# Swapping the softplus rounding step and the delta-times-u product between GpSimd and VectorE in the selective-scan phase

A Trainium2 kernel in raw Bass, reviewed for correctness before it was run.

## The reference

~~~python
import numpy as np
import jax
import jax.numpy as jnp
def _softmax(x, axis=-1):
    return jax.nn.softmax(x, axis=axis)
def _gelu(x):
    return jax.nn.gelu(x, approximate=True)
def _silu(x):
    return jax.nn.silu(x)
def _sigmoid(x):
    return jax.nn.sigmoid(x)
def _layernorm(x, axis=-1, eps=1e-5):
    m = jnp.mean(x, axis=axis, keepdims=True)
    v = jnp.var(x, axis=axis, keepdims=True)
    return (x - m) / jnp.sqrt(v + eps)
def _scatter_add(tgt, idx, src, axis=0):
    return tgt.at[idx].add(src)
def _segment_sum(src, seg, n):
    return jax.ops.segment_sum(src, seg, n)
kernel_name = 'mk_conv_preact_d2_conv_nchw96_61ad1a'
def setup_inputs(seed: int = 0):
    np.random.seed(seed)
    _w = jnp.asarray
    def _rec_inputs():
        import jax
        import jax.numpy as jnp
        _gk = jax.random.key(seed)
        x = -0.0008768 + 1.001 * jax.random.normal(jax.random.fold_in(_gk, 1), (2, 96, 96, 96), jnp.float32)
        return x
    x = _rec_inputs()
    def _L0_conv_setup():
        import jax, jax.numpy as jnp
        import numpy as np
        C_IN = 96
        D2 = 2 * C_IN
        D4 = 4 * D2
        N = 16
        DR = 6
        B, H, W = (2, 96, 96)
        def _selective_scan(u, delta, A, Bm, Cm, Dv):
            b, L, d4 = u.shape
            n = A.shape[1]
            def step(h, inps):
                u_t, dt, B_t, C_t = inps
                dA = jnp.exp(dt[:, :, None] * A)
                h = dA * h + (dt * u_t)[:, :, None] * B_t[:, None, :]
                y = jnp.einsum('bdn,bn->bd', h, C_t) + Dv * u_t
                return (h, y)
            h0 = jnp.zeros((b, d4, n), u.dtype)
            xs = (jnp.swapaxes(u, 0, 1), jnp.swapaxes(delta, 0, 1), jnp.swapaxes(Bm, 0, 1), jnp.swapaxes(Cm, 0, 1))
            _, ys = jax.lax.scan(step, h0, xs)
            return jnp.swapaxes(ys, 0, 1)
        key = jax.random.key(seed)
        ks = jax.random.split(key, 8)
        g = lambda k, shape, s: jax.random.normal(k, shape, jnp.float32) * s
        return {'x': jax.random.normal(ks[0], (B, C_IN, H, W), jnp.float32), 'W_in': g(ks[1], (C_IN, 2 * D2), 0.05), 'b_in': jnp.zeros((2 * D2,), jnp.float32), 'w_dw': g(ks[2], (D2, 1, 3, 3), 0.1), 'b_dw': jnp.zeros((D2,), jnp.float32), 'A_log': jnp.log(jnp.tile(jnp.arange(1.0, N + 1.0, dtype=jnp.float32), (D4, 1))), 'Dp': jnp.ones((D4,), jnp.float32), 'W_x': g(ks[3], (D4, DR + 2 * N), 0.05), 'W_delta': g(ks[4], (DR, D4), 0.1), 'b_delta': g(ks[5], (D4,), 0.1), 'ln_g': jnp.ones((D2,), jnp.float32), 'ln_b': jnp.zeros((D2,), jnp.float32), 'W_out': g(ks[6], (D2, C_IN), 0.05)}
    _L0_conv_all = _L0_conv_setup()
    _L0_conv_in = {k: v for k, v in _L0_conv_all.items() if k in ('W_in', 'b_in', 'w_dw', 'b_dw', 'A_log', 'Dp', 'W_x', 'W_delta', 'b_delta', 'ln_g', 'ln_b', 'W_out', )}
    del _L0_conv_all
    def _L1_conv_setup():
        import jax, jax.numpy as jnp
        import numpy as np
        IN_CH = 96
        OUT_CH = 96
        LATENT = 256
        BATCH, H, W = (2, 128, 128)
        def _linear(x, w, b):
            return x @ w.T + b
        def _s6(x, xw, xb, bcw, bcb, dw, db, yw, yb):
            u = _linear(x, xw, xb)
            bc = _linear(x, bcw, bcb)
            delta = _linear(x, dw, db)
            Bm, Cm = jnp.split(bc, 2, axis=-1)
            A_bar = jnp.exp(-jax.nn.softplus(delta))
            B_bar = (1.0 - A_bar) * Bm
            elems = (A_bar, B_bar * u)
            def combine(c1, c2):
                a1, b1 = c1
                a2, b2 = c2
                return (a1 * a2, a2 * b1 + b2)
            _, h = jax.lax.associative_scan(combine, elems, axis=1)
            y = Cm * h
            return _linear(y, yw, yb)
        key = jax.random.key(seed)
        ks = jax.random.split(key, 16)
        s = 0.02
        inp = {'x': jax.random.normal(ks[0], (BATCH, IN_CH, H, W), jnp.float32), 'xw': jax.random.normal(ks[1], (LATENT, IN_CH), jnp.float32) * s, 'xb': jnp.zeros((LATENT,), jnp.float32), 'bcw': jax.random.normal(ks[2], (2 * LATENT, IN_CH), jnp.float32) * s, 'bcb': jnp.zeros((2 * LATENT,), jnp.float32), 'dw': jax.random.normal(ks[3], (LATENT, IN_CH), jnp.float32) * s, 'db': jnp.zeros((LATENT,), jnp.float32), 'yw': jax.random.normal(ks[4], (LATENT, LATENT), jnp.float32) * s, 'yb': jnp.zeros((LATENT,), jnp.float32), 'mw': jax.random.normal(ks[5], (LATENT, 4 * LATENT), jnp.float32) * s, 'mb': jnp.zeros((LATENT,), jnp.float32), 'gw': jax.random.normal(ks[6], (LATENT, 4 * LATENT), jnp.float32) * s, 'gb': jnp.zeros((LATENT,), jnp.float32), 'ow': jax.random.normal(ks[7], (OUT_CH, LATENT), jnp.float32) * s, 'ob': jnp.zeros((OUT_CH,), jnp.float32)}
        return inp
    _L1_conv_all = _L1_conv_setup()
    _L1_conv_in = {k: v for k, v in _L1_conv_all.items() if k in ('xw', 'xb', 'bcw', 'bcb', 'dw', 'db', 'yw', 'yb', 'mw', 'mb', 'gw', 'gb', 'ow', 'ob', )}
    del _L1_conv_all
    return {
        "x": x,
        "L0_conv_W_in": _L0_conv_in["W_in"],
        "L0_conv_b_in": _L0_conv_in["b_in"],
        "L0_conv_w_dw": _L0_conv_in["w_dw"],
        "L0_conv_b_dw": _L0_conv_in["b_dw"],
        "L0_conv_A_log": _L0_conv_in["A_log"],
        "L0_conv_Dp": _L0_conv_in["Dp"],
        "L0_conv_W_x": _L0_conv_in["W_x"],
        "L0_conv_W_delta": _L0_conv_in["W_delta"],
        "L0_conv_b_delta": _L0_conv_in["b_delta"],
        "L0_conv_ln_g": _L0_conv_in["ln_g"],
        "L0_conv_ln_b": _L0_conv_in["ln_b"],
        "L0_conv_W_out": _L0_conv_in["W_out"],
        "L1_conv_xw": _L1_conv_in["xw"],
        "L1_conv_xb": _L1_conv_in["xb"],
        "L1_conv_bcw": _L1_conv_in["bcw"],
        "L1_conv_bcb": _L1_conv_in["bcb"],
        "L1_conv_dw": _L1_conv_in["dw"],
        "L1_conv_db": _L1_conv_in["db"],
        "L1_conv_yw": _L1_conv_in["yw"],
        "L1_conv_yb": _L1_conv_in["yb"],
        "L1_conv_mw": _L1_conv_in["mw"],
        "L1_conv_mb": _L1_conv_in["mb"],
        "L1_conv_gw": _L1_conv_in["gw"],
        "L1_conv_gb": _L1_conv_in["gb"],
        "L1_conv_ow": _L1_conv_in["ow"],
        "L1_conv_ob": _L1_conv_in["ob"],
    }
def reference(x, L0_conv_W_in, L0_conv_b_in, L0_conv_w_dw, L0_conv_b_dw, L0_conv_A_log, L0_conv_Dp, L0_conv_W_x, L0_conv_W_delta, L0_conv_b_delta, L0_conv_ln_g, L0_conv_ln_b, L0_conv_W_out, L1_conv_xw, L1_conv_xb, L1_conv_bcw, L1_conv_bcb, L1_conv_dw, L1_conv_db, L1_conv_yw, L1_conv_yb, L1_conv_mw, L1_conv_mb, L1_conv_gw, L1_conv_gb, L1_conv_ow, L1_conv_ob):
    import jax
    import jax.numpy as jnp
    def _L0_conv_ref(x, W_in, b_in, w_dw, b_dw, A_log, Dp, W_x, W_delta, b_delta, ln_g, ln_b, W_out):
        import jax, jax.numpy as jnp
        import numpy as np
        C_IN = 96
        D2 = 2 * C_IN
        D4 = 4 * D2
        N = 16
        DR = 6
        B, H, W = (2, 96, 96)
        def _selective_scan(u, delta, A, Bm, Cm, Dv):
            b, L, d4 = u.shape
            n = A.shape[1]
            def step(h, inps):
                u_t, dt, B_t, C_t = inps
                dA = jnp.exp(dt[:, :, None] * A)
                h = dA * h + (dt * u_t)[:, :, None] * B_t[:, None, :]
                y = jnp.einsum('bdn,bn->bd', h, C_t) + Dv * u_t
                return (h, y)
            h0 = jnp.zeros((b, d4, n), u.dtype)
            xs = (jnp.swapaxes(u, 0, 1), jnp.swapaxes(delta, 0, 1), jnp.swapaxes(Bm, 0, 1), jnp.swapaxes(Cm, 0, 1))
            _, ys = jax.lax.scan(step, h0, xs)
            return jnp.swapaxes(ys, 0, 1)
        b, c, Hh, Ww = x.shape
        d = W_in.shape[1] // 2
        xz = jnp.einsum('bchw,ce->bhwe', x, W_in) + b_in
        xx, z = jnp.split(xz, 2, axis=-1)
        xc = jnp.transpose(xx, (0, 3, 1, 2))
        xc = jax.lax.conv_general_dilated(xc, w_dw, (1, 1), 'SAME', feature_group_count=d, dimension_numbers=('NCHW', 'OIHW', 'NCHW')) + b_dw[None, :, None, None]
        xc = jax.nn.silu(xc)
        L = Hh * Ww
        flat = xc.reshape(b, d, L)
        flipped = xc[:, :, ::-1, ::-1].reshape(b, d, L)
        xl = jnp.swapaxes(jnp.concatenate([flat, flat, flipped, flipped], axis=1), 1, 2)
        A = -jnp.exp(A_log)
        x_dbl = xl @ W_x
        dr, n = (W_delta.shape[0], A.shape[1])
        dt_r = x_dbl[..., :dr]
        Bm = x_dbl[..., dr:dr + n]
        Cm = x_dbl[..., dr + n:]
        delta = jax.nn.softplus(dt_r @ W_delta + b_delta)
        y = _selective_scan(xl, delta, A, Bm, Cm, Dp)
        y = jnp.transpose(y.reshape(b, L, 4, d), (0, 2, 3, 1))
        y1 = y[:, 0].reshape(b, d, Hh, Ww)
        y2 = y[:, 1].reshape(b, d, Hh, Ww)
        y3 = y[:, 2].reshape(b, d, Hh, Ww)[:, :, ::-1, ::-1]
        y4 = y[:, 3].reshape(b, d, Hh, Ww)[:, :, ::-1, ::-1]
        yh = jnp.transpose(y1 + y2 + y3 + y4, (0, 2, 3, 1))
        mu = yh.mean(-1, keepdims=True)
        var = ((yh - mu) ** 2).mean(-1, keepdims=True)
        yn = (yh - mu) * jax.lax.rsqrt(var + 1e-05) * ln_g + ln_b
        out = yn * jax.nn.silu(z) @ W_out
        return jnp.transpose(out, (0, 3, 1, 2))
    def _L1_conv_ref(x, xw, xb, bcw, bcb, dw, db, yw, yb, mw, mb, gw, gb, ow, ob):
        import jax, jax.numpy as jnp
        import numpy as np
        IN_CH = 96
        OUT_CH = 96
        LATENT = 256
        BATCH, H, W = (2, 128, 128)
        def _linear(x, w, b):
            return x @ w.T + b
        def _s6(x, xw, xb, bcw, bcb, dw, db, yw, yb):
            u = _linear(x, xw, xb)
            bc = _linear(x, bcw, bcb)
            delta = _linear(x, dw, db)
            Bm, Cm = jnp.split(bc, 2, axis=-1)
            A_bar = jnp.exp(-jax.nn.softplus(delta))
            B_bar = (1.0 - A_bar) * Bm
            elems = (A_bar, B_bar * u)
            def combine(c1, c2):
                a1, b1 = c1
                a2, b2 = c2
                return (a1 * a2, a2 * b1 + b2)
            _, h = jax.lax.associative_scan(combine, elems, axis=1)
            y = Cm * h
            return _linear(y, yw, yb)
        B, C, Hh, Ww = x.shape
        s1 = x.transpose(0, 2, 3, 1).reshape(B, Hh * Ww, C)
        s2 = x.transpose(0, 3, 2, 1).reshape(B, Ww * Hh, C)
        s3 = s1[:, ::-1, :]
        s4 = s2[:, ::-1, :]
        p = (xw, xb, bcw, bcb, dw, db, yw, yb)
        y1 = _s6(s1, *p)
        y2 = _s6(s2, *p)
        y3 = _s6(s3, *p)
        y4 = _s6(s4, *p)
        y_cat = jnp.concatenate([y1, y2, y3, y4], axis=-1)
        y_merged = _linear(y_cat, mw, mb)
        gate = jax.nn.sigmoid(_linear(y_cat, gw, gb))
        out = _linear(y_merged * gate, ow, ob)
        return out.reshape(B, Hh, Ww, -1).transpose(0, 3, 1, 2)
    def _gn(v, G=32, eps=1e-5):
        B_, C_, H_, W_ = v.shape
        g = v.reshape(B_, G, C_ // G, H_, W_)
        m = jnp.mean(g, axis=(2, 3, 4), keepdims=True)
        s = jnp.var(g, axis=(2, 3, 4), keepdims=True)
        return ((g - m) / jnp.sqrt(s + eps)).reshape(v.shape)
    def _ln_c(v, eps=1e-6):
        m = jnp.mean(v, axis=1, keepdims=True)
        s = jnp.var(v, axis=1, keepdims=True)
        return (v - m) / jnp.sqrt(s + eps)
    def _ln_t(v, eps=1e-5):
        m = jnp.mean(v, axis=-1, keepdims=True)
        s = jnp.var(v, axis=-1, keepdims=True)
        return (v - m) / jnp.sqrt(s + eps)
    def _to_tokens(v):
        B_, C_, H_, W_ = v.shape
        return v.reshape(B_, C_, H_ * W_).transpose(0, 2, 1)
    def _from_tokens(t, like):
        B_, C_, H_, W_ = like.shape
        return t.transpose(0, 2, 1).reshape(B_, C_, H_, W_)
    x = x + _L0_conv_ref(_gn(x), L0_conv_W_in, L0_conv_b_in, L0_conv_w_dw, L0_conv_b_dw, L0_conv_A_log, L0_conv_Dp, L0_conv_W_x, L0_conv_W_delta, L0_conv_b_delta, L0_conv_ln_g, L0_conv_ln_b, L0_conv_W_out)
    x = x + _L1_conv_ref(_gn(x), L1_conv_xw, L1_conv_xb, L1_conv_bcw, L1_conv_bcb, L1_conv_dw, L1_conv_db, L1_conv_yw, L1_conv_yb, L1_conv_mw, L1_conv_mb, L1_conv_gw, L1_conv_gb, L1_conv_ow, L1_conv_ob)
    return x
_drawn_inputs = setup_inputs
def setup_inputs(seed=0):
    import zlib
    import numpy as np
    out = dict(_drawn_inputs(seed))
    spreads = {'L0_conv_b_in': (0.0, 0.1),
     'L0_conv_b_dw': (0.0, 0.1),
     'L0_conv_Dp': (1.0, 0.6),
     'L0_conv_ln_g': (1.0, 0.2),
     'L0_conv_ln_b': (0.0, 0.448),
     'L1_conv_xb': (0.0, 0.8),
     'L1_conv_bcb': (0.0, 0.8),
     'L1_conv_db': (0.0, 0.8),
     'L1_conv_yb': (0.0, 0.8),
     'L1_conv_mb': (0.0, 2.0),
     'L1_conv_gb': (0.0, 0.8),
     'L1_conv_ob': (0.0, 0.8)}
    factors = {'L0_conv_A_log': 8.0,
     'L0_conv_W_x': 8.0,
     'L0_conv_W_delta': 8.0,
     'L0_conv_b_delta': 8.0,
     'L1_conv_xw': 8.0,
     'L1_conv_bcw': 8.0,
     'L1_conv_dw': 8.0,
     'L1_conv_yw': 8.0,
     'L1_conv_mw': 5.833,
     'L1_conv_gw': 8.0,
     'L1_conv_ow': 2.69}
    for name, (base, spread) in spreads.items():
        noise = np.random.default_rng([zlib.crc32(name.encode()), seed]).standard_normal(out[name].shape)
        drawn = base * np.exp(spread * noise) if base else spread * noise
        out[name] = jnp.asarray(drawn.astype(out[name].dtype))
    for name, factor in factors.items():
        out[name] = (out[name] * factor).astype(out[name].dtype)
    return out
~~~

## The kernel before

This version passed the check below.

Parts that the change does not touch are left out, as marked.

~~~python
from contextlib import ExitStack
import concourse.bass as bass
from concourse import mybir
F32 = mybir.dt.float32
ALU = mybir.AluOpType
ACT = mybir.ActivationFunctionType
B, C, H, W = 2, 96, 96, 96
L = H * W
D = 192
N = 16
KT = 4 * D // 128
T = 512
NCH = L // T
TB = T // 128
KP = 4
R4 = 4 * W
NR = L // R4
PW = W + 2
XC = 80
DTR, B0, C0 = 6, 32, 64
LAT = 256
RB = 2 * R4
NB = L // RB
PB = NR + NB
S_XA, S_XD = 2, 4
S_DL, S_SP = 4, 6
S_CT, S_EV = 11, 13
NPASS = 4
EPS = 1e-5
K_ID, K_SEL, K_GM, K_MEAN = 0, 128, 192, 288
K_EPS = 416
K_END = 417
def vmamba_then_s6(nc, x, win, wdw, v192, wxp, alog, dp, wdel, wout, w1, b1, yw, yb, wt, bm, ow, ob, const, inner, out):
    ctx = ExitStack()
    with ctx:
        def sb(name, shape):
            return ctx.enter_context(nc.sbuf_tensor(name, shape, F32))
        def sem(name):
            return ctx.enter_context(nc.semaphore(name))
        u_d = nc.dram_tensor("u_d", [D, L], F32).ap()
        bc_d = nc.dram_tensor("bc_d", [2, N, 2, T], F32).ap()
        yf_d = nc.dram_tensor("yf_d", [D, L], F32).ap()
        yb_d = nc.dram_tensor("yb_d", [D, L], F32).ap()
        yc_d = nc.dram_tensor("yc_d", [4, LAT, L], F32).ap()
        mf_d = nc.dram_tensor("mf_d", [128, 8 * 2 * LAT], F32).ap()
# ... lines 46 to 73 left out
        AR = 44000
# ... lines 75 to 124 left out
        bank = [ctx.enter_context(nc.psum_tensor(f"bank{i}", [128, T], F32)) for i in range(8)]
        Y, DB, WB = bank[0:3], bank[3:6], bank[6:8]
# ... lines 127 to 156 left out
        NW = 22
        NBAR = 5
        OY = 3 * NCH
# ... lines 160 to 172 left out
        def _(sp):
# ... lines 174 to 194 left out
            with sp.Fori(0, B) as b:
# ... lines 196 to 216 left out
                def load_u(c, m):
                    sp.wait_ge(s_du, KT * m + 1)
                    alone(sp)
                    fwd, bwd = bass.ds(c * T, T), bass.ds(L - T - c * T, T)
                    sp.dma_start(uu[:, 0, :], u_d[0:128, fwd]).then_inc(s_u, 16)
                    sp.dma_start(uu[0:64, 1, :], u_d[128:D, fwd]).then_inc(s_u, 16)
                    sp.dma_start(uu[64:128, 1, :], u_d[128:D, fwd]).then_inc(s_u, 16)
                    sp.dma_start(uu[:, 2, :], u_d[0:128, bwd]).then_inc(s_u, 16)
                    sp.dma_start(uu[0:64, 3, :], u_d[128:D, bwd]).then_inc(s_u, 16)
                    sp.dma_start(uu[64:128, 3, :], u_d[128:D, bwd]).then_inc(s_u, 16)
                def store_c(m, q):
                    sp.wait_ge(s_xd, m + 1)
# ... lines 229 to 231 left out
                def store_y(c, m):
# ... lines 233 to 238 left out
                    sp.dma_start(yb_d[128:D, bwd], ys[64:128, 2, :]).then_inc(s_yst, 16)
                def spread_c(m, q, first, last):
                    alone(sp)
                    with sp.Fori(first, last) as p2:
                        for par in range(2):
                            p = p2 * 2 + par
                            pair = m * (N // 2) + p
                            sp.wait_ge(s_hc, 6 * pair + 1)
                            alone(sp)
                            sp.wait_ge(s_db, 4 * pair + 1)
                            alone(sp)
                            sp.dma_start(cb[:, par, :, :, :], bc_d[q, bass.ds(p * 2, 2), :, :].unsqueeze(0)
                                         .broadcast_to([128, 2, 2, T])).then_inc(s_cb[par], 16)
                def chunk(c, q, first, last):
                    m = b * NCH + c
                    sp.wait_ge(s_cst, 32 * (m + 1) + 1)
                    alone(sp)
                    spread_c(m, q, 0, 1)
                    if not last:
                        load_u(c + 1, m + 1)
                    if not first:
                        store_y(c - 1, m - 1)
                    spread_c(m, q, 1, 2)
                    if not last:
                        store_c(m + 1, 1 - q)
                    spread_c(m, q, 2, 4)
                load_u(0, b * NCH)
                store_c(b * NCH, 0)
                chunk(0, 0, True, False)
                with sp.Fori(0, (NCH - 2) // 2) as cp:
                    chunk(cp * 2 + 1, 1, False, False)
                    chunk(cp * 2 + 2, 0, False, False)
                chunk(NCH - 1, 1, False, True)
                store_y(NCH - 1, b * NCH + NCH - 1)
                sp.wait_ge(s_yst, (b + 1) * NCH * 64 + 1)
# ... lines 274 to 290 left out
                            for q in range(2):
                                r = r2 * 2 + q
                                i = (b * NPASS + o) * PB + back * NR + r
                                sp.wait_ge(s_ly, i + 3)
                                alone(sp)
                                sp.dma_start(yc_d[order + 2 * back, ct * 128:ct * 128 + 128, bass.ds(r * len_, len_)],
                                             l_y[:, q, 0:len_]).then_inc(s_lst[q], 16)
                for q in range(2):
                    sp.wait_ge(s_lst[q], (b + 1) * NPASS * PB * 8 + 1)
                    alone(sp)
                alone(sp)
                barrier(sp, b * NBAR + 4)
                sp.dma_start(m_f.rearrange("p k m -> p (k m)"), mf_d).then_inc(s_mfi, 16)
                with sp.Fori(0, NCH // 2) as c2:
                    for q in range(2):
                        c = c2 * 2 + q
                        m = b * NCH + c
                        sp.wait_ge(s_mp, 4 * (m + 1))
                        alone(sp)
                        sp.dma_start(m_y[:, q, :, :], yc_d.rearrange("d (k p) l -> p (d k) l", p=128)[:, :, bass.ds(c * T, T)]) \
                            .then_inc(s_ml[q], 16)
                barrier(sp, b * NBAR + 5)
            sp.wait_ge(s_mst, B * NCH * 16 + 1)
            alone(sp)
        @block.gpsimd
        def _(pool):
            pool.sem_inc(s_pp, 1)
            pool.sem_inc(s_hc, 7)
            pool.sem_inc(s_ly, 2)
            barrier(pool, 0)
            with pool.Fori(0, B) as b:
                pool.memset(p_xp, 0.0).then_inc(s_zero, 1)
                barrier(pool, b * NBAR + 1)
                def rest(m, k):
                    i = m * KT + k
                    pool.wait_ge(s_e, i + 2)
                    pool.wait_ge(s_dt, i + 1)
                    pool.tensor_scalar(qq, ee[:, k % 2, :], 1.0, -1.0, ALU.add, ALU.add).then_inc(s_q1, 1)
                def times_c(g, par, slot, piece):
                    cc = cb[:, slot, par, 1, :]
                    pool.wait_ge(s_ha, g + 3)
                    pool.tensor_tensor(hs[:, par, 0, :], hs[:, par, 0, :], cc, ALU.mult).then_inc(s_hc, 1)
                    if piece:
                        rest(*piece)
                    pool.wait_ge(s_scan, g * KT + 4 + KT)
                    pool.wait_ge(s_ns, g + 1)
                    pool.tensor_tensor(hs[:, par, 1, :], h[:, par, 2, :], h[:, par, 3, :], ALU.add).then_inc(s_hb, 1)
                    pool.wait_ge(s_hb, g + 1)
                    pool.tensor_tensor(hs[:, par, 1, :], hs[:, par, 1, :], cc, ALU.mult).then_inc(s_hc, 1)
                    pool.wait_ge(s_scan, g * KT + 6 + KT)
                    pool.tensor_tensor(hs[:, par, 2:4, :], h[:, par, 4:6, :], cc.unsqueeze(1).broadcast_to([128, 2, T]),
                                       ALU.mult).then_inc(s_hc, 1)
                def states(c, p4, piece_of):
                    for slot in range(2):
                        for j in range(2):
                            m = b * NCH + c
                            if j == 0:
                                pool.wait_ge(s_cb[slot], (m * (N // 4) + p4 + 1) * 16)
                            times_c(m * N + p4 * 4 + slot * 2 + j, j, slot, piece_of(slot * 2 + j))
                def chunk(c, last):
                    m1 = b * NCH + c + 1
                    nothing = lambda r: None
                    states(c, 0, nothing)
                    for p4 in range(1, 3):
                        k0 = p4 * 4 - S_SP
                        states(c, p4, nothing if last else lambda r: (m1, k0 + r) if 0 <= k0 + r < KT else None)
                    states(c, 3, nothing)
                for k in range(KT):
                    rest(b * NCH, k)
                with pool.Fori(0, NCH - 1) as c:
                    chunk(c, False)
                with pool.Fori(NCH - 1, NCH) as c:
                    with pool.Fori(0, N // 4) as p4:
                        states(c, p4, lambda r: None)
                barrier(pool, b * NBAR + 2)
                with pool.Fori(0, NCH // 2) as c2:
                    for q in range(2):
                        m = (b * (NCH // 2) + c2) * 2 + q
                        pool.wait_ge(s_pa, 2 * (m + 1) + 1)
                        pool.tensor_tensor(o_n[:, q, 0, :], o_n[:, q, 0, :], o_s[:, q, 0, :], ALU.mult).then_inc(s_pp, 1)
                        pool.tensor_tensor(o_n[0:64, q, 1, :], o_n[0:64, q, 1, :], o_s[0:64, q, 1, :], ALU.mult) \
                            .then_inc(s_pp, 1)
                barrier(pool, b * NBAR + 3)
                for o in range(NPASS):
                    def output(i, turns, q, n_, c_):
                        pool.wait_ge(s_lst[q], 16 * turns + 1)
                        pool.wait_ge(s_lh, i + 1 + 1)
                        pool.tensor_tensor(l_y[:, q, 0:n_], l_h[:, q, 0:n_], c_, ALU.mult).then_inc(s_ly, 1)
                    with pool.Fori(0, NR // 2) as r2:
                        for q in range(2):
                            r = r2 * 2 + q
                            pool.wait_ge(s_lc, (b * NPASS + o) * NR + r + 3)
                            output((b * NPASS + o) * PB + r, (b * NPASS + o) * (PB // 2) + r2, q, R4, l_c[:, bass.ds(r * R4, R4)])
                    for r in range(NB):
                        output((b * NPASS + o) * PB + NR + r, (b * NPASS + o) * (PB // 2) + (NR + r) // 2, r % 2, RB, backward(l_c, r))
                barrier(pool, b * NBAR + 4)
                barrier(pool, b * NBAR + 5)
        @block.scalar
        def _(act):
            for ahead in (s_pq, s_pa, s_mst, s_ev, s_pe, s_psi, s_pr):
                act.sem_inc(ahead, 1)
            act.sem_inc(s_us, 6)
            act.sem_inc(s_lc, 2)
            act.sem_inc(s_mg, 2)
            act.wait_ge(s_w, 16 * (NW + 1))
            act.activation(aneg[:, :], aneg[:, :], ACT.Exp).then_inc(s_e, 1)
            barrier(act, 0)
            def group_std(i):
                act.wait_ge(s_gp, 2 * i + 2)
                act.activation(gn[:, 5:6], WB[0][0:C, 1:2], ACT.Sqrt, bias=eps[0:C, :]).then_inc(s_gs, 1)
            with act.Fori(0, B) as b:
# ... lines 402 to 418 left out
                def softplus(m, k):
                    i = m * KT + k
                    act.wait_ge(s_dl, i + 1)
                    act.wait_ge(s_dt, (i - 1 if k >= 2 else m * KT) + 1)
                    act.activation(ee[:, k % 2, :], WB[k % 2][:, :], ACT.Abs).then_inc(s_abs, 1)
                    act.wait_ge(s_abs, i + 1)
                    act.activation(ee[:, k % 2, :], ee[:, k % 2, :], ACT.Exp, scale=-1.0).then_inc(s_e, 1)
                    act.wait_ge(s_e, i + 2)
                    act.activation(ll[:, k % 2, :], ee[:, k % 2, :], ACT.Ln, bias=1.0).then_inc(s_ln, 1)
                def stage_c(m, q, ks):
                    for k in ks:
                        act.wait_ge(s_ct, m * KP + k + 2)
                        act.copy(duT[:, q, :, k * 128:(k + 1) * 128], WB[k % 2][:, :].rearrange("p (b d) -> p b d", b=TB)) \
                            .then_inc(s_ev, 1)
                def state(c, q, n, par, piece=None):
                    g = (b * NCH + c) * N + n
                    act.wait_ge(s_d, (g + 1) * KP)
                    for t in range(TB):
                        last_z = act.activation(z[:, par, t, :], duT[:, q, t, :], ACT.Copy, scale=bt[:, q, t, bass.ds(n, 1)])
                    last_z.then_inc(s_z, 1)
                    for k in range(KT):
                        act.wait_ge(s_scan, g * KT + k + 1)
                        act.activation(dA[:, k, :], dt[:, q, k, :], ACT.Exp,
                                       scale=aneg[:, bass.ds(n * KT + k, 1)]).then_inc(s_exp, 1)
                        if k == 2 and piece:
                            softplus(*piece)
                def chunk(c, q, last):
                    m = b * NCH + c
                    act.wait_ge(s_ev, KP * (m + 1) + 1)
                    act.wait_ge(s_bt, m + 1)
                    act.wait_ge(s_dt, KT * (m + 1) + 1)
                    if last:
                        with act.Fori(0, N // 2) as p:
                            for par in range(2):
                                state(c, q, p * 2 + par, par)
                        return
                    with act.Fori(0, 2) as p:
                        for par in range(2):
                            state(c, q, p * 2 + par, par)
                    for n in range(4, N):
                        k = n - S_SP
                        state(c, q, n, n % 2, (m + 1, k) if 0 <= k < KT else None)
                        if n == S_XD:
                            stage_a(m + 1)
                        if n == S_SP - 1:
                            copy_bt(m + 1, 1 - q)
                        if n >= S_EV and 2 * (n - S_EV) < KP:
# ... lines 466 to 546 left out
        def _(dve):
            for ahead in (s_du, s_dt, s_pt, s_lh, s_yev, s_pc, s_mx, s_px):
                dve.sem_inc(ahead, 1)
            dve.sem_inc(s_scan, KT)
# ... lines 551 to 557 left out
            dve.wait_ge(s_w, 16 * (NW + 1))
            dve.tensor_tensor(wx[:, 0, 0:4:2, :], wx[:, 0, 0:4:2, :], wx[:, 1, 0:4:2, :], ALU.add)
            dve.tensor_tensor(wx[0:64, 0, 1:4:2, :], wx[0:64, 0, 1:4:2, :], wx[0:64, 1, 1:4:2, :], ALU.add)
            dve.tensor_tensor(dps[:, :, 0:2], dps[:, :, 0:2], dps[:, :, 2:4], ALU.add)
            dve.drain()
            dve.tensor_tensor(dsum[:, :], dps[:, :, 0], dps[:, :, 1], ALU.add)
            dve.wait_ge(s_e, 1)
            dve.tensor_scalar(aneg[:, :], aneg[:, :], -1.0, None, ALU.mult)
            for i in range(8):
                dve.wait_ge(s_ms, i + 1)
                dve.tensor_copy(s_mf[:, i, :], bank[i][:, :]).then_inc(s_mc, 1)
            dve.wait_ge(s_ms, 9)
            dve.tensor_tensor(bmf[:, :], bank[0][:, 0:4], bmt[:, :], ALU.add)
            barrier(dve, 0)
            def group_norm(i):
# ... lines 573 to 577 left out
                dve.tensor_tensor(gn[:, 1:2], mv[:, 0:1], gn[:, 0:1], ALU.subtract)
                dve.drain()
                dve.scalar_tensor_tensor(gn[:, 2:3], gn[:, 1:2], gn[:, 1:2], mv[:, 1:2], ALU.mult, ALU.add) \
                    .then_inc(s_gq, 1)
                dve.wait_ge(s_gs, i + 1)
                dve.reciprocal(gn[:, 3:4], gn[:, 5:6])
                dve.drain()
                dve.scalar_tensor_tensor(gn[:, 4:5], gn[:, 0:1], -1.0, gn[:, 3:4], ALU.mult, ALU.mult)
                dve.drain()
            with dve.Fori(0, B) as b:
                dve.wait_ge(s_xin, 32 * b + 16)
                for c in range(NCH):
                    dve.bn_stats(bnst[:, 6 * c:6 * c + 6], xr[:, c * T:(c + 1) * T])
                group_norm(b * 2)
                dve.tensor_scalar(wzs[:, :], wz[:, :], gn[:, 3:4], None, ALU.mult).then_inc(s_zw, 1)
                dve.wait_ge(s_bzp, b + 1)
                dve.tensor_tensor(bzs[:, 0:1], WB[1][:, 0:1], vec[:, 0:1], ALU.add)
                dve.tensor_tensor(bzs[0:64, 1:2], WB[1][0:64, 1:2], vec[0:64, 1:2], ALU.add)
                dve.wait_ge(s_cw, 32 * (b + 1))
                dve.tensor_tensor(p_wa, p_wa, p_wi.unsqueeze(1).broadcast_to([C + 1, 9, D]), ALU.mult).then_inc(s_wa, 1)
                dve.memset(p_wb[:, 9:12, 0:64], 0.0).then_inc(s_wb, 1)
                dve.memset(p_wb[:, 0:3, 64:128], 0.0).then_inc(s_wb, 1)
                dve.wait_ge(s_wa, b + 1)
                dve.tensor_copy(p_wb[:, 0:9, 0:64], p_wa[:, :, 128:D]).then_inc(s_wb, 1)
                dve.tensor_copy(p_wb[:, 3:12, 64:128], p_wa[:, :, 128:D]).then_inc(s_wb, 1)
                dve.wait_ge(s_zero, b + 1)
                dve.tensor_scalar(p_xp[0:C, 1:H + 1, 1:W + 1], xr.rearrange("c (h w) -> c h w", w=W), gn[:, 3:4],
                                  gn[:, 4:5], ALU.mult, ALU.add).then_inc(s_xp, 1)
                barrier(dve, b * NBAR + 1)
                dve.memset(xd[64:96, :], 0.0)
                dve.memset(xd[96:97, :], 1.0)
                dve.memset(carry[:, :, :], 0.0).then_inc(s_c0, 1)
                dve.wait_ge(s_c0, b + 1)
                def u_of(k):
                    return (uu[:, 0, :], uu[:, 0, :], uu[:, 2, ::-1], uu[:, 2, ::-1], uu[:, 1, :], uu[:, 3, ::-1])[k]
                def softplus(m, q, k):
                    i = m * KT + k
                    dve.wait_ge(s_q1, i + 1)
                    dve.tensor_tensor(qq, ee[:, k % 2, :], qq, ALU.subtract).then_inc(s_q2, 1)
                    dve.wait_ge(s_ln, i + 1)
                    dve.scalar_tensor_tensor(ll[:, k % 2, :], WB[k % 2][:, :], 0.0, ll[:, k % 2, :], ALU.max, ALU.add) \
                        .then_inc(s_m, 1)
                    dve.wait_ge(s_q2, i + 1)
                    dve.wait_ge(s_m, i + 1)
                    dve.tensor_tensor(dt[:, q, k, :], ll[:, k % 2, :], qq, ALU.add).then_inc(s_dt, 1)
                    dve.wait_ge(s_dt, i + 1 + 1)
                    if k == 0:
                        dve.wait_ge(s_ct, KP * m + 1)
                    dve.tensor_tensor(du[:, k, :] if k < KP else dud[:, q, k - KP, :], dt[:, q, k, :], u_of(k),
                                      ALU.mult).then_inc(s_du, 1)
                def scans(c, q, p4, r):
                    n, par, slot = p4 * 4 + r, r % 2, r // 2
                    g = (b * NCH + c) * N + n
                    def times_b(k):
                        i = k - KP
                        dve.wait_ge(s_scan, (g + 1) * KT + k - 2)
                        dve.tensor_tensor(DB[k % 3][:, :], dud[:, q, i, :], cb[:, slot, par, 0, :], ALU.mult) \
                            .then_inc(s_db, 1)
                    def scan(k):
                        if k == 0:
                            dve.wait_ge(s_ha, g + 1)
                        elif k % 2 == 0:
                            dve.wait_ge(s_hc, 3 * g + 2 + k // 2)
                        dve.wait_ge(s_exp, g * KT + k + 1)
                        if k < KP:
                            dve.wait_ge(s_d, (g + 2) * KP + k + 1)
                        else:
                            dve.wait_ge(s_db, g * (KT - KP) + k - KP + 6)
                        dve.tensor_tensor_scan(h[:, par, k, :], dA[:, k, :], DB[k % 3][:, :],
                                               carry[:, bass.ds(n, 1), k], ALU.mult, ALU.add).then_inc(s_scan, 1)
                    dve.wait_ge(s_car, g + 1)
                    scan(0)
                    scan(1)
                    scan(2)
                    if par == 0:
                        dve.wait_ge(s_cb[slot], ((b * NCH + c) * (N // 4) + p4 + 1) * 16)
                    times_b(4)
                    dve.wait_ge(s_ns, g + 1)
                    dve.wait_ge(s_scan, g * KT + 2 + KT)
                    dve.tensor_tensor(hs[:, par, 0, :], h[:, par, 0, :], h[:, par, 1, :], ALU.add).then_inc(s_ha, 1)
                    times_b(5)
                    scan(3)
                    scan(4)
# ... lines 661 to 663 left out
                    dve.tensor_copy(carry[:, bass.ds(n, 1), :].rearrange("p o k -> p (o k)"),
                                    h[:, par, :, T - 1]).then_inc(s_car, 1)
                def copy_y(m):
                    dve.wait_ge(s_ns, N * (m + 1) + 2)
# ... lines 668 to 671 left out
                    dve.tensor_copy(ys[64:128, 2, ::-1], Y[2][64:128, :]).then_inc(s_yev, 1)
                def chunk(c, q, first, last):
                    m = b * NCH + c
                    scans(c, q, 0, 0)
                    if not first:
                        copy_y(m - 1)
                    if last:
                        for r in range(1, 4):
                            scans(c, q, 0, r)
                        with dve.Fori(1, 4) as p4:
                            for r in range(4):
                                scans(c, q, p4, r)
                        return
                    for n in range(1, 12):
                        scans(c, q, n // 4, n % 4)
                        if 0 <= n - S_SP < KT:
                            softplus(m + 1, 1 - q, n - S_SP)
                    with dve.Fori(3, 4) as p4:
                        for r in range(4):
                            scans(c, q, p4, r)
                for k in range(KT):
                    softplus(b * NCH, 0, k)
                chunk(0, 0, True, False)
                with dve.Fori(0, (NCH - 2) // 2) as cp:
                    chunk(cp * 2 + 1, 1, False, False)
                    chunk(cp * 2 + 2, 0, False, False)
                chunk(NCH - 1, 1, False, True)
                copy_y(b * NCH + NCH - 1)
                barrier(dve, b * NBAR + 2)
                dve.wait_ge(s_xin, 32 * b + 32)
                alone(dve)
                with dve.Fori(0, NCH // 2) as c2:
                    m0 = b * NCH + c2 * 2
                    both = ((0, 128), (1, 64))
                    for q in range(2):
                        dve.wait_ge(s_pl[q], 96 * (b * (NCH // 2) + c2 + 1))
                        dve.wait_ge(s_pa, 2 * m0 + 1)
                        for j, n_ in both:
                            dve.scalar_tensor_tensor(o_g[0:n_, q, j, :], o_in[0:n_, q, 0, j, :], dsum[0:n_, j:j + 1],
                                                     o_in[0:n_, q, 1, j, :], ALU.mult, ALU.add).then_inc(s_p1, 1)
                    for q in range(2):
                        dve.wait_ge(s_p1, 2 * (m0 + q + 1))
                        for j, n_ in both:
                            dve.tensor_tensor(o_g[0:n_, q, j, :], o_g[0:n_, q, j, :], o_in[0:n_, q, 2, j, :], ALU.add) \
                                .then_inc(s_pg, 1)
                    for q in range(2):
# ... lines 718 to 722 left out
                    for q in range(2):
                        dve.wait_ge(s_pr, m0 + q + 2)
                        for j, n_ in both:
                            dve.tensor_tensor(o_g[0:n_, q, j, :], o_g[0:n_, q, j, :], o_rs[0:n_, q, :], ALU.mult) \
                                .then_inc(s_pt, 1)
                    for q in range(2):
                        c = c2 * 2 + q
                        at = bass.ds(c * T, T)
                        dve.wait_ge(s_po, m0 + q + 2)
                        dve.tensor_tensor(xr[:, at], WB[q][0:C, :], xr[:, at], ALU.add).then_inc(s_px, 1)
                        dve.wait_ge(s_px, m0 + q + 2)
                        dve.bn_stats(bnst[:, bass.ds(c * 6, 6)], xr[:, at])
                barrier(dve, b * NBAR + 3)
                group_norm(b * 2 + 1)
                dve.wait_ge(s_lw, 16 * (b + 1))
                dve.tensor_scalar(l_ws, l_w, gn[:, 3:4], None, ALU.mult).then_inc(s_lws, 1)
                dve.wait_ge(s_lbp, b + 1)
                dve.tensor_tensor(b1s[:, :], WB[1][:, 0:8], b1t[:, :], ALU.add)
                dve.drain()
                dve.tensor_scalar(nb1[:, :], b1s[:, 0:2], -1.0, None, ALU.mult).then_inc(s_lb, 1)
                for o in range(NPASS):
                    ct = o % 2
# ... lines 745 to 749 left out
                    def scan(i, q, n_, a_, v_):
                        dve.wait_ge(s_lh, i + 1)
                        dve.wait_ge(s_ly, i + 1)
                        dve.tensor_tensor_scan(l_h[:, q, 0:n_], a_, v_, l_h[:, 1 - q, n_ - 1:n_],
                                               ALU.mult, ALU.add).then_inc(s_lh, 1)
                    base = (b * NPASS + o) * PB
                    zero_state(base, R4, (b * NPASS + o) * 2 + 1)
                    with dve.Fori(0, NR // 2) as r2:
                        for q in range(2):
# ... lines 759 to 764 left out
                            dve.scalar_tensor_tensor(l_t[:, q, :], pb[1][:, 0:R4], b1s[:, 4 + ct:5 + ct],
                                                     l_sg[:, q, :], ALU.add, ALU.mult).then_inc(s_lt, 1)
                            dve.wait_ge(s_lt, i + 3)
                            dve.wait_ge(s_lp, 4 * i + 3)
                            dve.scalar_tensor_tensor(l_v[:, at], pb[2][:, 0:R4], b1s[:, 2 + ct:3 + ct],
                                                     l_t[:, q, :], ALU.add, ALU.mult).then_inc(s_lv, 1)
                            dve.wait_ge(s_lv, i + 3)
                            scan(base + r, q, R4, l_a[:, at], l_v[:, at])
# ... lines 773 to 776 left out
                def close(m, c):
                    dve.wait_ge(s_mo, m + 1)
                    dve.wait_ge(s_mst, 16 * m + 1)
                    dve.scalar_tensor_tensor(m_o, bank[4][0:C, :], obt[:, 0:1], xr[:, bass.ds(c * T, T)],
                                             ALU.add, ALU.add).then_inc(s_mx, 1)
                def products(m):
                    for j in range(2):
                        dve.wait_ge(s_mg, 2 * m + j + 3)
                        dve.wait_ge(s_mp, 8 + 4 * m + 2 * j + 2)
                        dve.scalar_tensor_tensor(m_p[:, j, :], bank[2 * j + 1][:, :], bmf[:, j:j + 1], m_g[:, j, :],
                                                 ALU.add, ALU.mult).then_inc(s_mr, 1)
                products(b * NCH)
                with dve.Fori(1, NCH) as c:
# ... lines 790 to 794 left out
        def _(pe):
            for ahead in (s_po, s_pv, s_ct):
                pe.sem_inc(ahead, 1)
            pe.sem_inc(s_d, 2 * KP)
            pe.sem_inc(s_ns, 2)
            pe.sem_inc(s_mp, 8)
# ... lines 801 to 819 left out
            with pe.Fori(0, B) as b:
# ... lines 821 to 835 left out
                                               start=(tap == 0), stop=(tap == 8))
                            mm.then_inc(s_cm, 1)
                        for tap in range(12):
                            row, col = tap // 3, tap % 3
                            mm = pe.matmul(bank[3 * q + 2][:, 0:R4], p_wb[:, tap, :],
                                           p_xe[:, bass.ds(r2 * 4 + row // 2, 4), row % 2, col:col + W],
                                           start=(tap == 0), stop=(tap == 11))
                        mm.then_inc(s_cm, 1)
                barrier(pe, b * NBAR + 1)
                def stage_a(m):
                    pe.wait_ge(s_u, 96 * (m + 1))
                    pe.wait_ge(s_ev, KP * m + 1)
                    o = WB[0][0:XC, :]
                    pe.matmul(o, wx[:, 0, 0, :], uu[:, 0, :], start=True, stop=False)
                    pe.matmul(o, wx[0:64, 0, 1, :], uu[0:64, 1, :], start=False, stop=False)
                    pe.matmul(o, wx[:, 0, 2, :], uu[:, 2, ::-1], start=False, stop=False)
                    pe.matmul(o, wx[0:64, 0, 3, :], uu[0:64, 3, ::-1], start=False, stop=True).then_inc(s_xm, 1)
                def turn_b(m):
                    pe.wait_ge(s_xd, m + 1)
                    alone(pe)
                    for t in range(TB):
                        mm = pe.transpose(WB[1][:, t * N:(t + 1) * N], xd[B0:B0 + N, t * 128:(t + 1) * 128],
                                          cst[B0:B0 + N, K_ID + B0:K_ID + B0 + N])
                    mm.then_inc(s_btp, 1)
                def delta(m, k):
                    i = m * KT + k
                    if k == 1:
                        pe.wait_ge(s_bt, m + 1)
                    if k >= 2:
                        pe.wait_ge(s_m, i - 1)
                    pe.matmul(WB[k % 2][:, :], wdl[:, k * 128:(k + 1) * 128], xd[0:97, :], start=True, stop=True) \
                        .then_inc(s_dl, 1)
                def stage_c(m, ks):
                    pe.wait_ge(s_du, KT * (m + 1) + 1)
                    for k in ks:
                        if k >= 2:
                            pe.wait_ge(s_ev, m * KP + k)
                        for t in range(TB):
                            mm = pe.transpose(WB[k % 2][:, t * 128:(t + 1) * 128], du[:, k, t * 128:(t + 1) * 128], ident)
                        mm.then_inc(s_ct, 1)
                def turn(g, par):
                    pe.wait_ge(s_z, g + 1)
                    for k in range(KP):
                        pe.wait_ge(s_scan, g * KT + k + 4)
                        for t in range(TB):
                            mm = pe.transpose(DB[k % 3][:, t * 128:(t + 1) * 128], z[:, par, t, k * 128:(k + 1) * 128], ident)
                        mm.then_inc(s_d, 1)
                def state_sum(g, par, m_first=None):
                    first = m_first is not None
                    if first:
                        pe.wait_ge(s_yev, 4 * m_first + 1)
                    for k in range(4):
                        if k < 3:
                            pe.wait_ge(s_hc, 3 * g + k + 8)
                        to, w = (Y[k][:, :], ident) if k < 2 else (Y[2][64 * (k - 2):64 * (k - 1), :], sel)
                        mm = pe.matmul(to, w, hs[:, par, k, :], start=first, stop=True, skip_group_check=True)
                    mm.then_inc(s_ns, 1)
                def chunk(c, last):
                    m = b * NCH + c
                    g0 = m * N
                    def pair(j):
                        turn(g0 + j * 2, 0)
                        state_sum(g0 + j * 2 - 1, 1)
                        turn(g0 + j * 2 + 1, 1)
                        state_sum(g0 + j * 2, 0)
                    turn(g0 + 1, 1)
                    state_sum(g0, 0, m)
                    if last:
                        with pe.Fori(1, N // 2) as j:
                            pair(j)
                    for n in range(1, N - 1 if not last else 1):
                        turn(g0 + n + 1, (n + 1) % 2)
                        state_sum(g0 + n, n % 2)
# ... lines 909 to 912 left out
                        if 0 <= n - S_DL < KT:
                            delta(m + 1, n - S_DL)
                        if n >= S_CT and 2 * (n - S_CT) < KP:
                            stage_c(m + 1, range(2 * (n - S_CT), 2 * (n - S_CT) + 2))
                    if not last:
                        turn(g0 + N, 0)
                    state_sum(g0 + N - 1, 1)
                stage_a(b * NCH)
                turn_b(b * NCH)
                for k in range(KT):
                    delta(b * NCH, k)
                stage_c(b * NCH, range(KP))
                turn(b * NCH * N, 0)
                with pe.Fori(0, NCH - 1) as c:
                    chunk(c, False)
                chunk(NCH - 1, True)
                barrier(pe, b * NBAR + 2)
                pe.wait_ge(s_xin, 32 * b + 32)
                alone(pe)
                with pe.Fori(0, NCH // 2) as c2:
                    m0 = b * NCH + c2 * 2
                    def both(to, w, v, last):
                        pe.matmul(to, w[0], v[:, 0, :], start=True, stop=False)
                        pe.matmul(to, w[1], v[0:64, 1, :], start=False, stop=True).then_inc(last, 1)
                    for q in range(2):
                        at = bass.ds((c2 * 2 + q) * T, T)
# ... lines 939 to 977 left out
                def mix(m, turns, q, j):
                    pe.wait_ge(s_ml[q], 16 * turns)
                    pe.wait_ge(s_mr if j % 2 else s_mg, 2 * m + j // 2 + 1)
                    col = (LAT if j % 2 == 0 else 0) + (j // 2) * 128
                    for k in range(8):
# ... lines 983 to 1005 left out
def kernel(**inputs):
# ... lines 1007 to 1063 left out
    for name, a in arrays.items():
        a = np.ascontiguousarray(a)
        feeds[f"in_{name}"] = a
        args.append(nc.dram_tensor(f"in_{name}", a.shape, _mybir.dt.from_np(a.dtype), kind="ExternalInput").ap())
    y = nc.dram_tensor("out_0", (B, C, L), F32, kind="ExternalOutput").ap()
# ... lines 1069 to 1072 left out
~~~

## The change

The change balances the two elementwise engines in the first layer's scan. VectorE now does the whole compensated softplus, including the `(ee + 1) - 1` step that GpSimd did before. GpSimd takes over the product of `dt` and `u` that fills `du` and `dud`. TensorE's `stage_c` now starts each transpose as soon as its own slice of `du` is ready, and waits on `s_m` for the `WB` banks. GpSimd's chunk loop is unrolled in pairs so that the `dt` and `dud` buffer index is static.

~~~diff
--- before.py
+++ after.py
@@ -320,49 +320,51 @@
             barrier(pool, 0)
             with pool.Fori(0, B) as b:
                 pool.memset(p_xp, 0.0).then_inc(s_zero, 1)
                 barrier(pool, b * NBAR + 1)
-                def rest(m, k):
-                    i = m * KT + k
-                    pool.wait_ge(s_e, i + 2)
-                    pool.wait_ge(s_dt, i + 1)
-                    pool.tensor_scalar(qq, ee[:, k % 2, :], 1.0, -1.0, ALU.add, ALU.add).then_inc(s_q1, 1)
-                def times_c(g, par, slot, piece):
+                def times_u(m, q, k):
+                    u = (uu[:, 0, :], uu[:, 0, :], uu[:, 2, ::-1], uu[:, 2, ::-1], uu[:, 1, :], uu[:, 3, ::-1])[k]
+                    pool.wait_ge(s_dt, m * KT + k + 2)
+                    if k == 0:
+                        pool.wait_ge(s_ct, KP * m + 1)
+                    pool.tensor_tensor(du[:, k, :] if k < KP else dud[:, q, k - KP, :], dt[:, q, k, :], u,
+                                       ALU.mult).then_inc(s_du, 1)
+                def times_c(g, par, slot):
                     cc = cb[:, slot, par, 1, :]
                     pool.wait_ge(s_ha, g + 3)
                     pool.tensor_tensor(hs[:, par, 0, :], hs[:, par, 0, :], cc, ALU.mult).then_inc(s_hc, 1)
-                    if piece:
-                        rest(*piece)
                     pool.wait_ge(s_scan, g * KT + 4 + KT)
                     pool.wait_ge(s_ns, g + 1)
                     pool.tensor_tensor(hs[:, par, 1, :], h[:, par, 2, :], h[:, par, 3, :], ALU.add).then_inc(s_hb, 1)
                     pool.wait_ge(s_hb, g + 1)
                     pool.tensor_tensor(hs[:, par, 1, :], hs[:, par, 1, :], cc, ALU.mult).then_inc(s_hc, 1)
                     pool.wait_ge(s_scan, g * KT + 6 + KT)
                     pool.tensor_tensor(hs[:, par, 2:4, :], h[:, par, 4:6, :], cc.unsqueeze(1).broadcast_to([128, 2, T]),
                                        ALU.mult).then_inc(s_hc, 1)
-                def states(c, p4, piece_of):
-                    for slot in range(2):
-                        for j in range(2):
-                            m = b * NCH + c
-                            if j == 0:
-                                pool.wait_ge(s_cb[slot], (m * (N // 4) + p4 + 1) * 16)
-                            times_c(m * N + p4 * 4 + slot * 2 + j, j, slot, piece_of(slot * 2 + j))
-                def chunk(c, last):
-                    m1 = b * NCH + c + 1
-                    nothing = lambda r: None
-                    states(c, 0, nothing)
-                    for p4 in range(1, 3):
-                        k0 = p4 * 4 - S_SP
-                        states(c, p4, nothing if last else lambda r: (m1, k0 + r) if 0 <= k0 + r < KT else None)
-                    states(c, 3, nothing)
+                def states(c, p4, next_q=None):
+                    for r in range(4):
+                        slot, j = r // 2, r % 2
+                        m = b * NCH + c
+                        if j == 0:
+                            pool.wait_ge(s_cb[slot], (m * (N // 4) + p4 + 1) * 16)
+                        times_c(m * N + p4 * 4 + r, j, slot)
+                        if next_q is not None and 0 <= p4 * 4 + r - S_SP < KT:
+                            times_u(m + 1, next_q, p4 * 4 + r - S_SP)
+                def chunk(c, q):
+                    with pool.Fori(0, 1) as p4:
+                        states(c, p4)
+                    states(c, 1, 1 - q)
+                    states(c, 2, 1 - q)
+                    with pool.Fori(3, 4) as p4:
+                        states(c, p4)
                 for k in range(KT):
-                    rest(b * NCH, k)
-                with pool.Fori(0, NCH - 1) as c:
-                    chunk(c, False)
-                with pool.Fori(NCH - 1, NCH) as c:
-                    with pool.Fori(0, N // 4) as p4:
-                        states(c, p4, lambda r: None)
+                    times_u(b * NCH, 0, k)
+                with pool.Fori(0, (NCH - 2) // 2) as cp:
+                    chunk(cp * 2, 0)
+                    chunk(cp * 2 + 1, 1)
+                chunk(NCH - 2, 0)
+                with pool.Fori(0, N // 4) as p4:
+                    states(NCH - 1, p4)
                 barrier(pool, b * NBAR + 2)
                 with pool.Fori(0, NCH // 2) as c2:
                     for q in range(2):
                         m = (b * (NCH // 2) + c2) * 2 + q
@@ -607,25 +609,21 @@
                 dve.memset(xd[64:96, :], 0.0)
                 dve.memset(xd[96:97, :], 1.0)
                 dve.memset(carry[:, :, :], 0.0).then_inc(s_c0, 1)
                 dve.wait_ge(s_c0, b + 1)
-                def u_of(k):
-                    return (uu[:, 0, :], uu[:, 0, :], uu[:, 2, ::-1], uu[:, 2, ::-1], uu[:, 1, :], uu[:, 3, ::-1])[k]
                 def softplus(m, q, k):
                     i = m * KT + k
+                    dve.wait_ge(s_e, i + 2)
+                    dve.wait_ge(s_dt, i + 1)
+                    dve.tensor_scalar(qq, ee[:, k % 2, :], 1.0, -1.0, ALU.add, ALU.add).then_inc(s_q1, 1)
                     dve.wait_ge(s_q1, i + 1)
                     dve.tensor_tensor(qq, ee[:, k % 2, :], qq, ALU.subtract).then_inc(s_q2, 1)
                     dve.wait_ge(s_ln, i + 1)
                     dve.scalar_tensor_tensor(ll[:, k % 2, :], WB[k % 2][:, :], 0.0, ll[:, k % 2, :], ALU.max, ALU.add) \
                         .then_inc(s_m, 1)
                     dve.wait_ge(s_q2, i + 1)
                     dve.wait_ge(s_m, i + 1)
                     dve.tensor_tensor(dt[:, q, k, :], ll[:, k % 2, :], qq, ALU.add).then_inc(s_dt, 1)
-                    dve.wait_ge(s_dt, i + 1 + 1)
-                    if k == 0:
-                        dve.wait_ge(s_ct, KP * m + 1)
-                    dve.tensor_tensor(du[:, k, :] if k < KP else dud[:, q, k - KP, :], dt[:, q, k, :], u_of(k),
-                                      ALU.mult).then_inc(s_du, 1)
                 def scans(c, q, p4, r):
                     n, par, slot = p4 * 4 + r, r % 2, r // 2
                     g = (b * NCH + c) * N + n
                     def times_b(k):
@@ -865,10 +863,11 @@
                         pe.wait_ge(s_m, i - 1)
                     pe.matmul(WB[k % 2][:, :], wdl[:, k * 128:(k + 1) * 128], xd[0:97, :], start=True, stop=True) \
                         .then_inc(s_dl, 1)
                 def stage_c(m, ks):
-                    pe.wait_ge(s_du, KT * (m + 1) + 1)
+                    pe.wait_ge(s_m, KT * (m + 1))
                     for k in ks:
+                        pe.wait_ge(s_du, KT * m + k + 2)
                         if k >= 2:
                             pe.wait_ge(s_ev, m * KP + k)
                         for t in range(TB):
                             mm = pe.transpose(WB[k % 2][:, t * 128:(t + 1) * 128], du[:, k, t * 128:(t + 1) * 128], ident)
~~~

## The check

The check is the build for the chip, then a run in the instruction-level simulator with its race detector on. The run must end, and the outputs must be finite and agree with the reference within bounds. The ways it can end:

A. it passes
B. a data race: two accesses to the same memory (SBUF, PSUM or DRAM) that nothing orders, a PSUM bank conflict among them
C. a semaphore race: a wait that different increments can meet, or an increment or clear that is not ordered with a wait and can change what the wait sees
D. deadlock or hang: instructions wait on each other for ever, whether the build finds the cycle, the simulator stops, or the run times out
E. NaN or inf turns up in an output or on the way
F. wrong values: finite, but they differ from the reference by more than the check allows
G. a read of memory that was never written or still holds another tile's data, or an access out of bounds
H. the build refuses the kernel: no space, an operand or instruction that the hardware rules do not allow, or a check of the builder such as low-precision accumulation
I. the chip stops the program with an error

## The review, before the run

**`dud` (least trusted).** GpSimd now writes `dud[:, q, k - KP, :]` in `times_u` for k = 4, 5. VectorE reads it in `times_b`, whose only waits are on `s_scan` (its own semaphore) and, before k = 4 of even states, `s_cb[slot]`. No VectorE wait names `s_du`.

The old order was indirect. `stage_c` waited for `s_du >= KT*(m+1)+1`, all six products. That reached VectorE through `s_ct`, `s_ev`, `s_z`, `s_d` and the wait in `scan`. The new `stage_c` waits for `KT * m + k + 2` with k at most 3. With one increment ahead, that is only products 0 to 3, so this chain no longer covers k = 4 and 5.

Other chains in steady state:
- The products of chunk m+1 are issued by GpSimd after states 6 to 11 of chunk m.
- At g = (m+1)·16, `scan(2)` waits for `s_hc >= 3g+3`. With 7 ahead, this needs the second increment of state g-2, which is state 14 of chunk m.
- State 14 follows both `dud` writes in GpSimd's order, so the read is ordered.

Other chains in the prologue, `times_u(b * NCH, 0, k)`:
- For b = 0, g = 0, `scan(2)` needs `s_hc >= 3`, but 7 are already there. For b = 1, g = 288, it needs 3g+3, while the previous batch left 3g+7. Neither wait shows that the new products ran.
- `s_ns >= g+1` is met by the 2 ahead.
- `s_cb[0]` comes from `spread_c(m, q, 0, 1)`, which SP issues before `load_u(c + 1, m + 1)`, the one wait that covers all six products.
- `s_exp` and `s_d` lead back through ScalarE and TensorE only to `s_du` for k = 3.

So at g = b·288, `times_b(4)` and `times_b(5)` have no happens-before edge from GpSimd's writes. State g+1 is exposed too: it needs `s_hc >= 3g+6`, and its `turn` precedes `state_sum(g0)`. From g+2 on, `s_hc` closes the gap. In time GpSimd probably finishes first, since transposes, copies and scaling lie between, so the values may be right. A detector that follows ordering should still report it.

**Checked and found safe**
- `du`: the k = 0 wait `s_ct >= KP*m+1` covers the previous chunk's transposes. Each transpose waits for its own `s_du`.
- `WB` in `stage_c`: `s_m >= KT*(m+1)` has no increments ahead, so all six VectorE reads are done. ScalarE's `Abs` reads precede them through `s_ln`.
- `qq` and `ee`: now used by VectorE after `s_e`, with `s_dt >= i+1`, `s_q1` and `s_q2` between steps. ScalarE reuses `ee` only after the `s_dt` of two pieces earlier.
- `dt`: GpSimd waits for `s_dt >= m*KT+k+2`, exactly piece k. The rewrite two chunks later is behind `s_hc`.
- `uu`: reads follow `s_u` through `stage_a`, `delta`, softplus and `s_dt`. SP overwrites `uu` only after `s_du` counts all six.
- `dud` write after read: GpSimd has waited on `s_scan` in chunk m before it overwrites the buffer of chunk m-1.
- `s_du`: VectorE's initial increment is before barrier 0, and GpSimd's are after it. Each chunk gives six.
- Trips: NCH = 18. The loop covers c = 0 to 15, then `chunk(NCH - 2, 0)`, then states of 17. Parities match VectorE's, and `p4` of 1 and 2 give k = 0 to 5 once each.
- Deadlock: VectorE's softplus waits on ScalarE and itself, not on `times_u`. Its next state needs GpSimd's state two earlier.
- Operands: all start at partition 0 and lie in SBUF. The fp32 arithmetic is unchanged.

Chances: A 19%, B 71%, C 3%, D 2%, E 0.5%, F 2%, G 1%, H 1%, I 0.5%.

Forecast: B

## The result

The version failed with a data race.

~~~text
RaceCondition: Single-core race (core 0)
READ(arena) without proper synchronization with prior op WRITE(arena) which is Pool instruction #11, but this READ is only synchronized with Pool instructions through #10.
Prior Instruction I-1520 :  PL TensorTensor wait:S[dt_ready]>=R[Pool_tmp_1517] out=[dt.float32@arena_set+38912:[[44000, 128], [1, 512]]] in=[dt.float32@arena_set+2048:[[44000, 128], [1, 512]], dt.float32@arena_set+32256:[[44000, 128], [1, 512]]] op=AluOpType.mult  update:S[du_ready]++1
Current Instruction I-6824 : DVE TensorTensor wait:S[scanned]>=R[DVE_tmp_6821] out=[dt.float32@bank4_set:[[512, 128], [1, 512]]] in=[dt.float32@arena_set+38912:[[44000, 128], [1, 512]], dt.float32@arena_set+27648:[[44000, 128], [1, 512]]] op=AluOpType.mult  update:S[dBu_by_vector]++1
  Fi
~~~

## The repair

A later version passed the same check. Against the failing version:

~~~diff
--- before.py
+++ after.py
@@ -664,18 +664,19 @@
                 def copy_y(m):
                     dve.wait_ge(s_ns, N * (m + 1) + 2)
                     dve.wait_ge(s_yst, 64 * m + 1)
                     dve.tensor_copy(ys[:, 0, :], Y[0][:, :]).then_inc(s_yev, 1)
                     dve.tensor_copy(ys[:, 1, ::-1], Y[1][:, :]).then_inc(s_yev, 1)
                     dve.tensor_copy(ys[0:64, 2, :], Y[2][0:64, :]).then_inc(s_yev, 1)
                     dve.tensor_copy(ys[64:128, 2, ::-1], Y[2][64:128, :]).then_inc(s_yev, 1)
                 def chunk(c, q, first, last):
                     m = b * NCH + c
+                    dve.wait_ge(s_du, KT * (m + 1) + 1)
                     scans(c, q, 0, 0)
                     if not first:
                         copy_y(m - 1)
                     if last:
                         for r in range(1, 4):
                             scans(c, q, 0, r)
                         with dve.Fori(1, 4) as p4:
                             for r in range(4):
                                 scans(c, q, p4, r)
~~~

## Why

**The fault.** The change moves the product that fills `dud` from VectorE to GpSimd, in `times_u`. In the same edit it weakens the wait in `stage_c` whose chain to VectorE had covered all six products of a chunk. `times_b` on VectorE still waits only on `s_scan` and then reads `dud[:, q, i, :]`.

**Reading the message.**
- The write is a GpSimd `mult` that waits on `dt_ready` and increments `du_ready`, so it is the `tensor_tensor` of `times_u`.
- The read is a VectorE `mult` into bank4 that increments `dBu_by_vector`. `DB` is `bank[3:6]`, so bank4 is `DB[1]`. With `DB[k % 3]` and k of 4 or 5, that is `times_b(4)`.
- Both name offset 38912, which is therefore `dud[:, q, 0, :]`, the k = 4 product.
- The `dt` operand is at 2048 = 4 × 512, which fits k = 4 and q = 0. The arena layout is left out, so this is inferred.
- The low GpSimd count, #11, points to the prologue `times_u(b * NCH, 0, k)` of the first batch.

**The arithmetic for m = 0.** VectorE raises `s_du` by one ahead, and GpSimd's products take it to 2, 3, 4, 5, 6 and 7. The new `stage_c` waits for `KT * m + k + 2`, which at its last slice, k = 3, is 5. That proves products 0 to 3 only.

This knowledge reaches VectorE by a chain:
1. `stage_c` raises `s_ct`.
2. ScalarE copies to `duT` and raises `s_ev`.
3. ScalarE writes `z` and raises `s_z`.
4. TensorE's `turn` raises `s_d`.
5. VectorE's `scan` waits for `(g + 2) * KP + k + 1`.

The fifth product raises `s_du` to 6, which nothing on this chain asks for. That agrees with "only synchronized with Pool instructions through #10" when the writer is #11, provided #10 is the k = 3 product. Before the change, `stage_c` waited for `KT * (m + 1) + 1` = 7, so the same chain covered all six.

VectorE's wait on `s_hc`, which GpSimd raises, does not help at g = 0. `scan(2)` needs `s_hc` of 3, and 7 were given ahead.

**The repair.** It adds one line at the top of VectorE's `chunk`: `dve.wait_ge(s_du, KT * (m + 1) + 1)`. For m = 0 this is 7, and 7 cannot be reached before the sixth product completes. For the first chunk of the second batch, m = 18, it is 115 = 1 + 6 × 19, again all six.

This is a true edge from the writer's completion to the reader, so it cures the race and does not merely silence the check. The weaker per-slice waits in `stage_c` stay, so TensorE can still start early. In the later chunks of each batch `s_hc` already orders the pair, since `scan(2)` there waits on GpSimd work issued after the products, and the new wait is redundant there. No other line changes.

**Not settled.** The tool stopped at this one pair. By the code, `times_b(5)`, the next state and the first chunk of the second batch were exposed too, but no run shows them. Whether the values would have been wrong is also not shown.

## On a chip

Yes, potentially: the overview page of the Trainium skill says the engines run independently and that unsynchronised access to shared memory is a real hazard, so VectorE could read `dud` before GpSimd's write lands and use old arena contents as `dt * u`. Much work lies between the two in the code, so GpSimd would probably finish first and the fault might show rarely or never; no chip run is shown.

## The review in hindsight

The review forecast the right letter and named the buffer, the reader and the trip. The deciding step was to ask which VectorE wait leads back to products 4 and 5. It found none: "The new `stage_c` waits for `KT * m + k + 2` with k at most 3." It then tried each other chain with numbers and separated steady state, where `s_hc` orders the pair, from the prologue, where "7 are already there".

The message confirms the `times_b(4)` read and the missing k = 4 product. The repair adds the direct wait on `s_du` whose absence the review noted in "No VectorE wait names `s_du`."

Its further claims, that `times_b(5)`, state g+1 and the second batch are exposed, follow from the code, but the run stopped too early to show them. The places it called safe were left unchanged in the version that passed. No real flaw stands out.

## What to carry to other kernels

When work moves from one engine to another, list every reader of the moved buffer and find, for each, a wait that leads back to the new writer. When a wait is weakened from "all pieces" to "this piece", look for other engines that got their ordering through it without naming the semaphore. Count the first trip separately: semaphores raised ahead can satisfy there the very wait that orders the pair in steady state.
